# A change to a kernel

A Trainium2 kernel in raw Bass. Each change is traced through the code before it is run; then its result is given, and at the end why.

## The inputs

From the reference program:

~~~python
kernel_name = 'mk_decoder_postln_d1_seqx_r4_c3e902'
~~~

The reference program's inputs, by name, type and shape:

~~~text
x: float32 [8, 256, 512]
ctx_2048: float32 [8, 256, 512]
L0_attn_slope_rate: float32 [16, 1, 1]
L0_attn_Wqkv: float32 [6144, 512]
L0_attn_Wg: float32 [2048, 512]
L0_attn_norm_w: float32 [2048]
L0_attn_Wo: float32 [512, 2048]
L0_xattn_time_decay: float32 [512]
L0_xattn_time_first: float32 [512]
L0_ffn_w_fc: float32 [2048, 512]
L0_ffn_w_proj: float32 [512, 2048]
~~~

## The kernel

This version passes the check below. Parts that the changes do not touch are left out, as marked.

~~~python
from contextlib import ExitStack
import concourse.bass as bass
from concourse import mybir
P = 128
F32 = mybir.dt.float32
F32R = mybir.dt.float32r
F16 = mybir.dt.float16
ALU = mybir.AluOpType
ACT = mybir.ActivationFunctionType
AX_X = mybir.AxisListType.X
BATCH, SEQ, HID = 8, 256, 512
TOKENS = BATCH * SEQ
HEADS, DH = 16, 128
INNER = 2048
KT = HID // P
FT = INNER // P
GT = 512
GROUPS = TOKENS // GT
TILES = TOKENS // P
BT = SEQ // P
PROJ = 4
UNITS = HEADS * GROUPS
CHUNKS = 16
CW = KT * INNER * 2 // CHUNKS
LN_EPS = 1e-5
FFN_EPS = 1e-6
RMS_EPS = 1.1920928955078125e-07
X_SCALE = 64.0
H_SCALE = 8.0
ABS_HEADS = 4
TERN_HEADS = 8
def decoder_layer(nc, x_t, x_rows, ctx_t, w_heads, slopes, norm_w, decay, first, w_ffn, out):
    with ExitStack() as ctx:
        def sem(name):
            return ctx.enter_context(nc.semaphore(name))
        def sb(name, shape, dt=F32, stack=ctx):
            return stack.enter_context(nc.sbuf_tensor(name, shape, dt))
        bank = [ctx.enter_context(nc.psum_tensor(f"bank{i}", [P, 512], F32)) for i in range(8)]
# ... lines 39 to 65 left out
        NORMS = NX, NR, NH, NO = range(4)
# ... lines 67 to 96 left out
        gated = sb("gated", [P, GT], F32, att)
        u_hi = sb("u_hi", [P, GT], F32R, att)
        u_lo = sb("u_lo", [P, GT], F32R, att)
        o_sq = sb("o_sq", [P, GT], F32, att)
        w_raw = sb("w_raw", [P, CW], F32, att)
        dist_i = o_sq[:, 0:SEQ].bitcast(mybir.dt.int32)
        att.close()
        ffn = ExitStack()
        x_in = sb("x_in", [P, BT, HID], F32, ffn)
        x1 = sb("x1", [P, BT, HID], F32, ffn)
        key = sb("key", [P, 2, KT, SEQ], F32, ffn)
        val = sb("val", [P, KT, SEQ], F32, ffn)
        xq_hi = sb("xq_hi", [P, BT, KT, P], F16, ffn)
        xq_lo = sb("xq_lo", [P, BT, KT, P], F16, ffn)
        x2 = sb("x2", [P, 2, BT, HID], F32, ffn)
        ek1 = sb("ek1", [P, KT, SEQ], F32, ffn)
        ek2 = sb("ek2", [P, KT, SEQ], F32, ffn)
        num = sb("num", [P, KT, SEQ], F32, ffn)
        den = sb("den", [P, KT, SEQ], F32, ffn)
        aa = sb("aa", [P, KT, SEQ], F32, ffn)
        bb = sb("bb", [P, KT, SEQ], F32, ffn)
        hid_sq = sb("hid_sq", [P, INNER], F32, ffn)
        t1 = sb("t1", [P, KT, SEQ], F32, ffn)
        t2 = sb("t2", [P, KT, SEQ], F32, ffn)
        col_sum = sb("col_sum", [P, HID], F32, ffn)
        hid = sb("hid", [P, BT, INNER], F32, ffn)
        hq_hi = sb("hq_hi", [P, BT, FT, P], F16, ffn)
        hq_lo = sb("hq_lo", [P, BT, FT, P], F16, ffn)
        sc_x = sb("sc_x", [P, BT], F32, ffn)
        sc_fc = sb("sc_fc", [P, BT], F32, ffn)
        sc_pr = sb("sc_pr", [P, BT], F32, ffn)
        hsum = sb("hsum", [P, BT, 4], F32, ffn)
        hsum_dump = sb("hsum_dump", [P, 4], F32, ffn)
        nmean = sb("nmean", [P, BT], F32, ffn)
        hssq = sb("hssq", [P, BT], F32, ffn)
        y_out = sb("y_out", [P, BT, HID], F32, ffn)
        ffn.close()
        slopes_in, small_in = sem("slopes_in"), sem("small_in")
        xraw_in = [sem(f"xraw_in{i}") for i in range(KT + GROUPS - 1)]
        wq_in, wraw_in, woraw_in = sem("wq_in"), sem("wraw_in"), sem("woraw_in")
        fraw_in = sem("fraw_in")
        x_hi_ok, x_lo_ok, x_zeroed = sem("x_hi_ok"), sem("x_lo_ok"), sem("x_zeroed")
        wsplit_hi, wsplit = sem("wsplit_hi"), sem("wsplit")
        wo_scaled, wo_hi_ok, wo_split = sem("wo_scaled"), sem("wo_hi_ok"), sem("wo_split")
        pool_const, dist_ok, dve_const = sem("pool_const"), sem("dist_ok"), sem("dve_const")
        decay_exp, decays_ok, ident_ok = sem("decay_exp"), sem("decays_ok"), sem("ident_ok")
        tri_ok = sem("tri_ok")
        projected, evacuated = sem("projected"), sem("evacuated")
# ... lines 145 to 151 left out
        abs_ok, abs_two_ok, gamma_ok = sem("abs_ok"), sem("abs_two_ok"), sem("gamma_ok")
        thr_ok, picked, terned = sem("thr_ok"), sem("picked"), sem("terned")
        sq_total, rms_in_ok, rms_ok = sem("sq_total"), sem("rms_in_ok"), sem("rms_ok")
        xin_in, ctx_in = sem("xin_in"), sem("ctx_in")
        dec_exp, ew_ok, states0 = sem("dec_exp"), sem("ew_ok"), sem("states0")
        bias_ok, aa0_ok = sem("bias_ok"), sem("aa0_ok")
        dstep = sem("dstep")
        var_ok = [sem(f"var_ok{k}") for k in NORMS]
        rstd_ok = [sem(f"rstd_ok{k}") for k in NORMS]
        x1_ok, x1_turned, key_ok = sem("x1_ok"), sem("x1_turned"), sem("key_ok")
        ek1_ok, ek2_ok, bv_ok, ev_ok = sem("ek1_ok"), sem("ek2_ok"), sem("bv_ok"), sem("ev_ok")
        den_ok, num_ok = sem("den_ok"), sem("num_ok")
        inv_ok, y_ok = sem("inv_ok"), sem("y_ok")
        scans_ok, r_ok, r_turned, x2_ok = sem("scans_ok"), sem("r_ok"), sem("r_turned"), sem("x2_ok")
        xq_turned, xqh_ok, xql_ok = sem("xq_turned"), sem("xqh_ok"), sem("xql_ok")
        fc_done, gelu_ok, mean_ok = sem("fc_done"), sem("gelu_ok"), sem("mean_ok")
        hsq_ok = sem("hsq_ok")
        shift_ok = [sem(f"shift_ok{k}") for k in NORMS]
        hq_turned, hqh_ok, hql_ok = sem("hq_turned"), sem("hqh_ok"), sem("hql_ok")
        col_done, col_ok = sem("col_done"), sem("col_ok")
        pr_done, pr_read, scfc_ok, out_ok, stored = sem("pr_done"), sem("pr_read"), sem("scfc_ok"), sem("out_ok"), sem("stored")
        PJ = bank[0:2]
        SC = bank[2:4]
        OT, VT = bank[4], bank[5]
        YB = bank[6:8]
        Q, K, V, G = range(PROJ)
        TR = bank[0:2]
        FC = bank[2:4]
        HT = bank[4:6]
        PR = bank[6:8]
        block = ctx.enter_context(nc.Block())
        def first_keys(t):
            return t[:, :].rearrange("p (b j) -> p b j", b=2)[:, :, 0:P]
        def wait(eng, s, value):
            if not isinstance(value, int) or value > 0:
                eng.wait_ge(s, value)
        @block.sync
        def _(sp):
# ... lines 190 to 205 left out
            def load_wo(h):
                sp.wait_ge(wsplit, PROJ * h + 1)
                sp.dma_start(raw[:, 0, :], w_heads[h, :, PROJ, :]).then_inc(woraw_in, 16)
            def load_next_head(h, after):
                sp.wait_ge(wo_split, h + 1)
                sp.dma_start(raw[:, :, :], w_heads[after, :, 0:PROJ, :]).then_inc(wraw_in, 16)
            def load_ffn(read, count, chunk):
                sp.wait_ge(read, count)
                sp.dma_start(w_raw[:, :], w_ffn[chunk, :, :]).then_inc(fraw_in, 16)
            def load_head_a(h, after, chunks):
                load_wo(h)
                load_ffn(abs_ok, 4 * h - 3, chunks[0])
                load_next_head(h, after)
                for i in range(1, 4):
                    load_ffn(abs_ok, 4 * h - 3 + i, chunks[i])
# ... lines 221 to 237 left out
            def load_rows(b):
                wait(sp, x1_ok, BT * b)
                sp.dma_start(x_in[:, :, :], x_rows[b, :, :, :]).then_inc(xin_in, 16)
            def load_ctx(b):
                wait(sp, ev_ok, b)
                sp.dma_start(val[:, :, :], ctx_t[b, :, :, :]).then_inc(ctx_in, 16)
            def store(b):
                sp.wait_ge(out_ok, BT * b + BT)
                sp.dma_start(out[b, :, :, :], y_out[:, :, :]).then_inc(stored, 16)
            sp.wait_ge(projected, PROJ * (UNITS - 3))
            load_rows(0)
# ... lines 249 to 265 left out
        def _(pe):
# ... lines 267 to 307 left out
            def turn_v(u):
                pe.wait_ge(evacuated, PROJ * u + V + 1)
                wait(pe, v_ready, u)
                for t in range(KT):
                    last = nc.tensor.transpose(VT[:, t * P:(t + 1) * P], v_t[:, t * P:(t + 1) * P], ident[:, :])
                last.then_inc(v_turned, 1)
# ... lines 314 to 322 left out
            def square_totals(g0, g1):
                for t in range(KT * g0, KT * g1):
                    last = mm(VT[:, t:t + 1], sq_sum[:, t // 4, (t % 4) * P:(t % 4 + 1) * P], ones[:, 0:1],
                              start=True, stop=True)
                last.then_inc(sq_total, 1)
# ... lines 328 to 336 left out
            def unit(h, g, lag1=True, lag2=True, fresh=False, final=False, turn=False):
                u = GROUPS * h + g
                before2 = h if g >= 2 else h - 1
                if lag1:
                    scores(u - 1, 0)
                    scores(u - 1, 1)
                if final:
                    pe.wait_ge(sq_added, UNITS - 3)
                    pe.wait_ge(v_ready, UNITS - 2)
                    square_totals(0, 1)
                project(h, g, Q, fresh)
                if turn:
                    pe.wait_ge(masked, 2 * u)
                    turn_x1(0, SC)
                if lag2:
                    output(before2, u - 2, 0)
                    output(before2, u - 2, 1)
                project(h, g, K)
                if lag2:
                    output(before2, u - 2, 2)
                    output(before2, u - 2, 3)
                project(h, g, V)
                if lag1:
                    mix(u - 1)
                project(h, g, G)
                if final:
                    pe.wait_ge(rms_in_ok, 1)
                turn_v(u)
# ... lines 365 to 379 left out
            def turn_back(b, keys):
                pe.wait_ge(r_ok, 2 * b + 2)
                pe.wait_ge(key_ok, 2 * keys)
                for t in range(BT):
                    for ct in range(KT):
                        last = nc.tensor.transpose(TR[t][:, ct * P:(ct + 1) * P], num[:, ct, t * P:(t + 1) * P],
                                                   ident[:, :])
                last.then_inc(r_turned, 1)
# ... lines 388 to 418 left out
            def proj(b, t, j0=0, j1=4):
# ... lines 420 to 430 left out
                if j1 == 4:
                    last.then_inc(pr_done, 1)
            def row(b, s, first=False, next_row=True, second_row=True):
                for f in range(4):
                    fc(b, 0, f)
                if first:
                    pe.wait_ge(sq_added, UNITS)
                    pe.wait_ge(v_ready, UNITS)
                    square_totals(1, GROUPS)
                    pe.wait_ge(gate_done, UNITS)
                    pe.wait_ge(squared, UNITS)
                elif second_row:
                    turn_x1(b + 2, TR, BT * b + BT)
                for f in range(4):
                    fc(b, 1, f)
                    if first and f == 1:
                        pe.wait_ge(rms_in_ok, 2)
                    turn_h(b, 0, f)
                if first:
                    pe.wait_ge(y_added, 4 * UNITS)
                proj(b, 0, 0, 2)
                if next_row:
                    turn_back(b + 1, b + 3 if second_row and not first else b + 2)
                turn_h(b, 1, 0)
                turn_h(b, 1, 1)
                proj(b, 0, 2, 4)
                turn_h(b, 1, 2)
                turn_h(b, 1, 3)
                if next_row:
                    turn_x2(b + 1, 1 - s)
                if first:
                    turn_x1(b + 2, TR, 2 * BT)
                proj(b, 1)
# ... lines 464 to 471 left out
            U = UNITS
# ... lines 473 to 498 left out
        def _(act):
            fn = nc.scalar.activation
            def decay(h):
                wait(act, masked, 2 * GROUPS * (h - 1))
                fn(decays[:, bass.ds(h & 1, 1), :], dist[:, :], ACT.Exp,
                   scale=neg_slope[:, bass.ds(h, 1)]).then_inc(decay_exp, 1)
            def split_x(g, kt):
                act.wait_ge(xraw_in[kt] if g == 0 else xraw_in[KT + g - 1], 16)
                fn(x_hi[:, g, kt, :], resid[:, 4 * g + kt, :], ACT.Copy).then_inc(x_hi_ok, 1)
            def evacuate(u, j):
                act.wait_ge(projected, PROJ * u + j + 1)
# ... lines 510 to 519 left out
                if j == G:
                    fn(dst, src, ACT.Tanh, scale=0.5).then_inc(evacuated, 1)
                else:
                    fn(dst, src, ACT.Silu).then_inc(evacuated, 1)
            def square(u):
                act.wait_ge(gate_done, u + 1)
                wait(act, sq_added, u)
                fn(o_sq[:, :], OT[:, :], ACT.Square).then_inc(squared, 1)
            def split_q(u):
                act.wait_ge(evacuated, PROJ * u + Q + 1)
                fn(q_hi[:, :], q_t[:, :], ACT.Copy).then_inc(q_hi_ok, 1)
            def split_k(u):
                act.wait_ge(evacuated, PROJ * u + K + 1)
                fn(k_hi[:, :, :], first_keys(k_t), ACT.Copy).then_inc(k_hi_ok, 1)
            def split_probs(u):
                for b in range(2):
                    act.wait_ge(masked_off, 2 * u + b + 1)
                    fn(p_hi[:, b, :], probs[:, b, 0:SEQ], ACT.Copy).then_inc(p_hi_ok, 1)
            def copy_v(u):
                act.wait_ge(v_turned, u + 1)
                wait(act, mixed, u)
                fn(v_hi[:, :, :], first_keys(VT), ACT.Copy).then_inc(v_hi_ok, 1)
                fn(v_r[:, :, :], VT[:, :].rearrange("p (a b) -> p a b", a=KT), ACT.Copy).then_inc(v_ready, 1)
            def copy_key(b, s, turned):
                act.wait_ge(x1_turned, b + 1)
                wait(act, r_ok, 2 * b - 2)
                for c in range(2):
                    fn(key[:, s, 2 * c:2 * c + 2, :], turned[c][:, :].rearrange("p (a b) -> p a b", a=2),
                       ACT.Copy).then_inc(key_ok, 1)
            def exps1(b, s):
                act.wait_ge(key_ok, 2 * b + 2)
                wait(act, bv_ok, b)
                wait(act, scans_ok, 2 * KT * b - KT)
                for c in range(KT):
                    fn(ek1[:, c, :], key[:, s, c, :], ACT.Exp,
                       bias=u_neg[:, c:c + 1]).then_inc(ek1_ok, 1)
            def exps2(b, s):
                wait(act, den_ok, b)
                wait(act, ev_ok, b)
                for c in range(KT):
                    fn(ek2[:, c, :], key[:, s, c, :], ACT.Exp,
                       bias=u_min[:, c:c + 1]).then_inc(ek2_ok, 1)
            def unit(h, g, lag1=True, split=None, first_row=False):
                u = GROUPS * h + g
                for j in (Q, K, V):
                    evacuate(u, j)
                    if j == Q:
                        split_q(u)
                        if lag1:
                            split_probs(u - 1)
                        if first_row:
                            copy_key(0, 0, SC)
                            act.wait_ge(bias_ok, 2)
                            exps1(0, 0)
                            exps2(0, 0)
                    if j == K:
                        split_k(u)
                    if j == K and split:
                        for kt in range(KT):
                            split_x(split, kt)
                if lag1:
                    square(u - 1)
                evacuate(u, G)
                copy_v(u)
# ... lines 584 to 588 left out
            for g in range(GROUPS):
                unit(0, g, g >= 1, split=g + 1 if g < GROUPS - 1 else None)
                if g == 1:
                    decay(1)
                    act.wait_ge(small_in, 16 * 3)
                    fn(exp_dec[:, :], dec[:, :], ACT.Exp).then_inc(dec_exp, 1)
                    act.wait_ge(dec_exp, 1)
                    fn(ew[:, :], exp_dec[:, :], ACT.Exp, scale=-1.0).then_inc(ew_ok, 1)
            with act.Fori(1, HEADS - 1) as h:
                for g in range(GROUPS):
# ... lines 599 to 603 left out
            def split_x2(b):
                for t in range(BT):
                    act.wait_ge(xq_turned, BT * b + t + 1)
                    fn(xq_hi[:, t, :, :], FC[t][:, :].rearrange("p (a b) -> p a b", a=KT), ACT.Copy,
                       scale=X_SCALE).then_inc(xqh_ok, 1)
            def gelu(b, t, f):
                n = BT * b + t
                if f == 0:
                    wait(act, hq_turned, 4 * (n - 1))
                act.wait_ge(fc_done, 4 * n + f + 1)
                fn(hid[:, t, f * 512:(f + 1) * 512], FC[f % 2][:, :], ACT.Gelu, scale=sc_fc[:, t:t + 1],
                   accum_out=hsum[:, t, f:f + 1]).then_inc(gelu_ok, 1)
            def mean(b, t):
                n = BT * b + t
                act.wait_ge(gelu_ok, 4 * n + 4)
                wait(act, pr_read, n - 1)
                fn(hsum_dump[:, :], hsum[:, t, :], ACT.Identity, scale=-1.0 / INNER,
                   accum_out=nmean[:, t:t + 1]).then_inc(mean_ok, 1)
            def variance(b, t):
                n = BT * b + t
                act.wait_ge(mean_ok, n + 1)
                fn(hid_sq[:, :], hid[:, t, :], ACT.Square, bias=nmean[:, t:t + 1],
                   accum_out=hssq[:, t:t + 1]).then_inc(hsq_ok, 1)
            def result_norm(b):
                act.wait_ge(shift_ok[NO], b + 1)
                for t in range(BT):
                    fn(y_out[:, t, :], y_out[:, t, :], ACT.Identity, scale=rstd[:, NO, t:t + 1],
                       bias=nshift[:, NO, t:t + 1]).then_inc(out_ok, 1)
            def second_norm(b, s):
                act.wait_ge(shift_ok[NR], b + 1)
                for t in range(BT):
                    fn(x2[:, s, t, :], TR[t][:, :], ACT.Identity, scale=rstd_r[:, 0, t:t + 1],
                       bias=nshift[:, NR, t:t + 1]).then_inc(x2_ok, 1)
            def input_norm(b):
                act.wait_ge(shift_ok[NX], b - 1)
                for t in range(BT):
                    fn(x1[:, t, :], x1[:, t, :], ACT.Identity, scale=rstd[:, NX, t:t + 1],
                       bias=nshift[:, NX, t:t + 1]).then_inc(x1_ok, 1)
            def split_h(b, t, j):
                n = BT * b + t
                if j == 0:
                    wait(act, pr_done, n - 1)
                act.wait_ge(hq_turned, 4 * n + j + 1)
                fn(hq_hi[:, t, 4 * j:4 * j + 4, :], HT[j % 2][:, :].rearrange("p (a b) -> p a b", a=4),
                   ACT.Identity, scale=h_scale[:, 0:1]).then_inc(hqh_ok, 1)
            def row(b, s, first=False, next_row=True, second_row=True):
                if second_row and not first:
                    input_norm(b + 2)
                act.wait_ge(scfc_ok, b + 1)
                for f in range(4):
                    gelu(b, 0, f)
                mean(b, 0)
                if second_row and not first:
                    copy_key(b + 2, s, TR)
                for f in range(4):
                    gelu(b, 1, f)
                    split_h(b, 0, f)
                    if f == 0:
                        variance(b, 0)
                mean(b, 1)
                variance(b, 1)
                if not first:
                    result_norm(b - 1)
                split_h(b, 1, 0)
                split_h(b, 1, 1)
                if second_row and not first:
                    exps1(b + 2, s)
                if next_row:
                    second_norm(b + 1, 1 - s)
                if first:
                    input_norm(b + 2)
                split_h(b, 1, 2)
                split_h(b, 1, 3)
                if next_row:
                    split_x2(b + 1)
                if first:
                    copy_key(b + 2, s, TR)
                    exps1(b + 2, s)
                if second_row:
                    exps2(b + 2, s)
            split_probs(UNITS - 1)
            copy_key(1, 1, TR)
            exps1(1, 1)
            exps2(1, 1)
            square(UNITS - 1)
            second_norm(0, 0)
            split_x2(0)
            row(0, 0, first=True)
            with act.Fori(0, (BATCH - 4) // 2) as i:
                row(2 * i + 1, 1)
                row(2 * i + 2, 0)
            row(BATCH - 3, 1)
            row(BATCH - 2, 0, second_row=False)
            row(BATCH - 1, 1, next_row=False, second_row=False)
            result_norm(BATCH - 1)
        @block.vector
        def _(dve):
            v = nc.vector
            stt, tt, ts = v.scalar_tensor_tensor, v.tensor_tensor, v.tensor_scalar
            def split_w(h, j):
                if isinstance(h, int) and h == 0 and j == Q:
# ... lines 705 to 711 left out
                tt(w_lo[:, j, :, :], raw[:, j, :].rearrange("p (a b) -> p a b", a=KT),
                   w_hi[:, j, :, :].bitcast(F32), ALU.subtract).then_inc(wsplit, 1)
            def split_wo(h):
                dve.wait_ge(woraw_in, 16 * h + 16)
# ... lines 716 to 719 left out
                dve.wait_ge(wo_hi_ok, h + 1)
                tt(wo_lo[:, :], raw[:, 0, :], wo_hi[:, :].bitcast(F32), ALU.subtract).then_inc(wo_split, 1)
            def mask(h, u, b):
                dve.wait_ge(scored, 2 * u + b + 1)
                wait(dve, mixed, u)
                hh = bass.ds(h & 1, 1)
                tt(probs[:, b, 0:SEQ], SC[b][:, 0:SEQ], decays[:, hh, :], ALU.mult).then_inc(masked_off, 1)
                tt(probs[:, b, SEQ:SEQ + P], SC[b][:, SEQ:SEQ + P], decays[:, hh, 0:P], ALU.mult).then_inc(masked, 1)
            def split_q(u):
                dve.wait_ge(q_hi_ok, u + 1)
                wait(dve, scored, 2 * u)
                tt(q_lo[:, :], q_t[:, :], q_hi[:, :].bitcast(F32), ALU.subtract).then_inc(q_split, 1)
            def split_k(u):
                dve.wait_ge(k_hi_ok, u + 1)
                tt(k_lo[:, :, :], first_keys(k_t), k_hi[:, :, :].bitcast(F32), ALU.subtract).then_inc(k_split, 1)
            def split_v(u):
                dve.wait_ge(v_ready, u + 1)
                tt(v_lo[:, :, :], v_r[:, :, :].rearrange("p (b j) f -> p b j f", b=2)[:, :, 0, :],
                   v_hi[:, :, :].bitcast(F32), ALU.subtract).then_inc(v_split, 1)
            def split_probs(u):
                for b in range(2):
                    dve.wait_ge(p_hi_ok, 2 * u + b + 1)
                    tt(p_lo[:, b, :], probs[:, b, 0:SEQ], p_hi[:, b, :].bitcast(F32),
                       ALU.subtract).then_inc(p_split, 1)
            def add_y(u, g, t):
                dve.wait_ge(y_done, 4 * u + t + 1)
                if t == 0:
                    wait(dve, y_added, 4 * u)
                tt(resid[:, 4 * g + t, :], resid[:, 4 * g + t, :], YB[t % 2][:, :], ALU.add).then_inc(y_added, 1)
            def gate(u):
                dve.wait_ge(mixed, u + 1)
                dve.wait_ge(evacuated, PROJ * u + G + 1)
                stt(gated[:, :], g_t[:, :], 1.0, OT[:, :], ALU.add, ALU.mult).then_inc(gate_done, 1)
                wait(dve, y_done, 4 * u)
                dve.wait_ge(gate_done, u + 1)
                v.tensor_copy(u_hi[:, :], gated[:, :]).then_inc(u_hi_ok, 1)
                dve.wait_ge(u_hi_ok, u + 1)
                tt(u_lo[:, :], gated[:, :], u_hi[:, :].bitcast(F32), ALU.subtract).then_inc(u_ok, 1)
            def split_x(g, kt):
                dve.wait_ge(x_hi_ok, KT * g + kt + 1)
                tt(x_lo[:, g, kt, :], resid[:, 4 * g + kt, :], x_hi[:, g, kt, :].bitcast(F32),
                   ALU.subtract).then_inc(x_lo_ok, 1)
            def unit(h, g, lag1=True, lag2=True, split=None, final=False, first_row=False):
                u = GROUPS * h + g
                h1 = h if g >= 1 else h - 1
                if g == 1:
                    dve.wait_ge(decays_ok, h + 1)
                if lag1:
                    mask(h1, u - 1, 0)
                    mask(h1, u - 1, 1)
                    split_v(u - 1)
                if g == 0 and lag1:
                    split_w(h, G)
                if lag2:
                    add_y(u - 2, (g - 2) % GROUPS, 0)
                    add_y(u - 2, (g - 2) % GROUPS, 1)
                if lag1:
                    split_probs(u - 1)
                split_q(u)
                if first_row:
                    input_sum(1)
                    dve.wait_ge(states0, 1)
                    bb_states(0)
                    early_input_norm(1)
                if lag2:
                    add_y(u - 2, (g - 2) % GROUPS, 2)
                    add_y(u - 2, (g - 2) % GROUPS, 3)
                split_k(u)
                if split:
                    for kt in range(KT):
                        split_x(split, kt)
                if final:
                    mean_squares(0, 1)
                    dve.wait_ge(rms_ok, 1)
                    input_sum(0)
                    early_input_norm(0)
                if lag1:
                    gate(u - 1)
# ... lines 798 to 824 left out
                def magnitude(g):
                    c = 4 * h - 4 + g
                    dve.wait_ge(fraw_in, 16 * c + 16)
                    v.tensor_reduce(abs_sum[:, bass.ds(c, 1)], w_raw[:, :], axis=AX_X, op=ALU.add,
                                    apply_absolute_value=True).then_inc(abs_ok, 1)
                head(h, magnitude)
            dve.wait_ge(abs_ok, CHUNKS)
            v.tensor_reduce(abs_two[:, :], abs_sum[:, :].rearrange("p (a b) -> p a b", a=2), axis=AX_X,
                            op=ALU.add).then_inc(abs_two_ok, 1)
            dve.wait_ge(gamma_ok, 1)
            half_n = 0.5 / (HID * INNER)
            for k in range(2):
                cols = thr[:, k, :].rearrange("p (a b) -> p a b", a=2)
                src = SC[0][:, 0:2].rearrange("p (a b) -> p a b", b=1).broadcast_to([P, 2, CHUNKS // 2])
                sign = (1.0, -1.0)[k]
                ts(cols, src, sign * half_n, sign * 0.5 * FFN_EPS, ALU.mult, ALU.add).then_inc(thr_ok, 1)
            n_w = HID * INNER
            ts(w_fc_scale[:, :], SC[0][:, 0:1], -1.0 / (n_w * X_SCALE), None, ALU.mult).then_inc(thr_ok, 1)
            ts(h_inv[:, :], SC[0][:, 0:1], 1.0 / (n_w * H_SCALE), FFN_EPS / H_SCALE, ALU.mult,
               ALU.add).then_inc(thr_ok, 1)
            dve.wait_ge(thr_ok, 4)
            v.reciprocal(h_scale[:, :], h_inv[:, :]).then_inc(thr_ok, 1)
            ts(w_pr_scale[:, :], SC[0][:, 1:2], -1.0 / n_w, h_inv[:, 0:1], ALU.mult, ALU.mult).then_inc(thr_ok, 1)
            dve.wait_ge(thr_ok, 6)
            def ternarise(c):
                cc = bass.ds(c, 1)
                dve.wait_ge(fraw_in, 16 * (CHUNKS + c) + 16)
                ts(tern[:, cc, :], w_raw[:, :], thr[:, 0, cc], None, ALU.is_gt).then_inc(picked, 1)
                dve.wait_ge(picked, c + 1)
                stt(tern[:, cc, :], w_raw[:, :], thr[:, 1, cc], tern[:, cc, :], ALU.is_lt, ALU.subtract).then_inc(terned, 1)
            h0 = ABS_HEADS + 1
            with dve.Fori(h0, h0 + TERN_HEADS) as h:
# ... lines 857 to 860 left out
                def __init__(self):
                    self.base, self.n = 0, 0
                def next(self):
                    self.n += 1
                    return self.base + self.n
            steps = Count()
            def link(ins):
                ins.then_inc(dstep, 1)
                dve.wait_ge(dstep, steps.next())
            def step(ins):
                ins.then_inc(dstep, 1)
                return steps.next()
            def after(value):
                dve.wait_ge(dstep, value)
            def bn(k, t, src):
                return step(v.bn_stats(stats[:, k, t, :], src))
            def aggregate(k, t):
                after(step(v.bn_aggr(mv[:, k, t, :], stats[:, k, t, :])))
            def variances(k, eps):
                aggregate(k, 0)
                step(ts(var_e[:, k, 0:1], mv[:, k, 0, 1:2], eps, None, ALU.add))
                aggregate(k, 1)
                ts(var_e[:, k, 1:2], mv[:, k, 1, 1:2], eps, None, ALU.add).then_inc(var_ok[k], 1)
            def shift(k, b):
                dve.wait_ge(rstd_ok[k], b + 1)
                stt(nshift[:, k, :], mv[:, k, :, 0], -1.0, rstd[:, k, :], ALU.mult, ALU.mult).then_inc(shift_ok[k], 1)
            def input_sum(b):
                dve.wait_ge(xin_in, 16 * b + 16)
                wait(dve, x1_turned, b)
                for t in range(BT):
                    i = bass.ds(BT * b + t, 1)
                    last = step(stt(x1[:, t, :], resid[:, i, :], rms[:, i], x_in[:, t, :], ALU.mult, ALU.add))
                after(last)
                after(bn(NX, 0, x1[:, 0, :]))
                bn(NX, 1, x1[:, 1, :])
                variances(NX, LN_EPS)
            def early_input_norm(b):
                dve.wait_ge(rstd_ok[NX], b + 1)
                for t in range(BT):
                    ts(x1[:, t, :], x1[:, t, :], mv[:, NX, t, 0:1], rstd[:, NX, t:t + 1], ALU.subtract,
                       ALU.mult).then_inc(x1_ok, 1)
            def bb_state(b, c):
                v.tensor_tensor_scan(bb[:, c, 1:SEQ], ew[:, c:c + 1].broadcast_to([P, SEQ - 1]), ek1[:, c, 0:SEQ - 1], 0.0,
                                     ALU.mult, ALU.add).then_inc(scans_ok, 1)
            def bb_states(b):
                dve.wait_ge(ek1_ok, KT * b + KT)
                for c in range(KT):
                    bb_state(b, c)
            def aa_states(b):
                dve.wait_ge(bv_ok, b + 1)
                for c in range(KT):
                    v.tensor_tensor_scan(aa[:, c, 1:SEQ], ew[:, c:c + 1].broadcast_to([P, SEQ - 1]), t1[:, c, 0:SEQ - 1], 0.0,
                                         ALU.mult, ALU.add).then_inc(scans_ok, 1)
            def invert(b, half):
                if half == 0:
                    dve.wait_ge(den_ok, b + 1)
                c = slice(2 * half, 2 * half + 2)
                v.reciprocal(den[:, c, :], den[:, c, :]).then_inc(inv_ok, 1)
            def split_x2(b):
                for t in range(BT):
                    dve.wait_ge(xqh_ok, BT * b + t + 1)
                    stt(xq_lo[:, t, :, :], FC[t][:, :].rearrange("p (a b) -> p a b", a=KT), X_SCALE, xq_hi[:, t, :, :],
                        ALU.mult, ALU.subtract).then_inc(xql_ok, 1)
            def split_h(b, t, j):
                dve.wait_ge(hqh_ok, 4 * (BT * b + t) + j + 1)
                stt(hq_lo[:, t, 4 * j:4 * j + 4, :], HT[j % 2][:, :].rearrange("p (a b) -> p a b", a=4),
                    h_scale[:, 0:1], hq_hi[:, t, 4 * j:4 * j + 4, :], ALU.mult, ALU.subtract).then_inc(hql_ok, 1)
            def second_stats(b):
                dve.wait_ge(r_turned, b + 1)
                after(bn(NR, 0, TR[0][:, :]))
                bn(NR, 1, TR[1][:, :])
                for t in range(BT):
                    aggregate(NR, t)
                    step(ts(var_r[:, 0, t:t + 1], mv[:, NR, t, 1:2], LN_EPS, None, ALU.add))
                    last = ts(var_r[:, 1, t:t + 1], mv[:, NR, t, 1:2], 1.0 + FFN_EPS, FFN_EPS * LN_EPS, ALU.mult,
                              ALU.add)
                    if t == 0:
                        step(last)
                last.then_inc(var_ok[NR], 1)
            def second_shift(b):
                dve.wait_ge(rstd_ok[NR], b + 1)
                stt(nshift[:, NR, :], mv[:, NR, :, 0], -1.0, rstd_r[:, 0, :], ALU.mult,
                    ALU.mult).then_inc(shift_ok[NR], 1)
                return step(tt(sc_x[:, :], var_r[:, 0, :], rstd_r[:, 0, :], ALU.mult))
            def fc_scale(b, root):
                after(root)
                link(tt(sc_x[:, :], sc_x[:, :], rstd_r[:, 1, :], ALU.mult))
                wait(dve, gelu_ok, 4 * BT * b)
                ts(sc_fc[:, :], sc_x[:, :], w_fc_scale[:, 0:1], None, ALU.mult).then_inc(scfc_ok, 1)
            def result(b, t, s):
                n = BT * b + t
                dve.wait_ge(pr_done, n + 1)
                dve.wait_ge(mean_ok, n + 1)
                if t == 0:
                    wait(dve, stored, 16 * b)
                stt(y_out[:, t, :], col_sum[:, :], nmean[:, t:t + 1], PR[t][:, :], ALU.mult,
                    ALU.add).then_inc(pr_read, 1)
                dve.wait_ge(pr_read, n + 1)
                return step(stt(y_out[:, t, :], y_out[:, t, :], sc_pr[:, t:t + 1], x2[:, s, t, :], ALU.mult, ALU.add))
            def row(b, s, first=False, next_row=True, second_row=True, third_row=True):
                if not first:
                    summed = result(b - 1, 1, 1 - s)
                if next_row:
                    invert(b + 1, 0)
                if not first:
                    after(summed)
                    bn(NO, 1, y_out[:, 1, :])
                    variances(NO, LN_EPS)
                if next_row:
                    invert(b + 1, 1)
                split_h(b, 0, 0)
                if next_row:
                    aa_states(b + 1)
                split_h(b, 0, 1)
                if not first:
                    shift(NO, b - 1)
                split_h(b, 0, 2)
                split_h(b, 0, 3)
                if third_row and not first:
                    input_sum(b + 3)
                if next_row:
                    second_stats(b + 1)
                split_h(b, 1, 0)
                if next_row:
                    root = second_shift(b + 1)
                if third_row and not first:
                    shift(NX, b + 3)
                if first:
                    shift(NX, b + 2)
                split_h(b, 1, 1)
                if next_row:
                    fc_scale(b + 1, root)
                dve.wait_ge(hsq_ok, BT * b + BT)
                ts(var_e[:, NH, :], hssq[:, :], 1.0 / INNER, FFN_EPS, ALU.mult, ALU.add).then_inc(var_ok[NH], 1)
                if second_row and not first:
                    bb_states(b + 2)
                split_h(b, 1, 2)
                split_h(b, 1, 3)
                if next_row:
                    split_x2(b + 1)
                dve.wait_ge(rstd_ok[NH], b + 1)
                link(ts(sc_pr[:, :], rstd[:, NH, :], w_pr_scale[:, 0:1], None, ALU.mult))
                after(result(b, 0, s))
                bn(NO, 0, y_out[:, 0, :])
                if first:
                    bb_states(b + 2)
                    input_sum(b + 3)
                    shift(NX, b + 3)
            def mean_squares(g0, g1):
                n = 1 if g0 == 0 else 2
                dve.wait_ge(sq_total, n)
                c = slice(KT * g0, KT * g1)
                ts(rms_in[:, c], VT[:, c], 1.0 / INNER, RMS_EPS, ALU.mult, ALU.add).then_inc(rms_in_ok, 1)
            def scale_columns():
                dve.wait_ge(col_done, 1)
                ts(col_sum[:, :], FC[1][:, :], h_scale[:, 0:1], None, ALU.mult).then_inc(col_ok, 1)
            ts(u_neg[:, :], fst[:, :], -1.0, 0.0, ALU.mult, ALU.min).then_inc(bias_ok, 1)
            ts(u_min[:, :], fst[:, :], 0.0, None, ALU.min).then_inc(bias_ok, 1)
            dve.wait_ge(ew_ok, 1)
            head(HEADS - 1, lambda g: None)
            U = UNITS
            mask(HEADS - 1, U - 1, 0)
            mask(HEADS - 1, U - 1, 1)
            split_v(U - 1)
            split_probs(U - 1)
            invert(0, 0)
            for t in range(2):
                add_y(U - 2, (U - 2) % GROUPS, t)
            invert(0, 1)
            aa_states(0)
            for t in range(2, 4):
                add_y(U - 2, (U - 2) % GROUPS, t)
            scale_columns()
            gate(U - 1)
            bb_states(1)
            second_stats(0)
            root = second_shift(0)
            fc_scale(0, root)
            for t in range(2):
                add_y(U - 1, (U - 1) % GROUPS, t)
            split_x2(0)
            for t in range(2, 4):
                add_y(U - 1, (U - 1) % GROUPS, t)
            mean_squares(1, GROUPS)
            dve.wait_ge(rms_ok, 2)
            dve.wait_ge(y_added, 4 * UNITS)
            dve.wait_ge(col_ok, 1)
# ... lines 1048 to 1066 left out
        def _(pool):
            g_ = nc.gpsimd
            g_.memset(ident[:, :], 0.0).then_inc(pool_const, 1)
            g_.memset(ones[:, :], 1.0).then_inc(pool_const, 1)
            g_.memset(ones16[:, :], 1.0).then_inc(pool_const, 1)
            g_.memset(neg_half[:, :], -0.5).then_inc(pool_const, 1)
            g_.memset(sq_sum[:, :, :], 0.0).then_inc(pool_const, 1)
            g_.iota(dist_i, [[1, SEQ]], 0, -1).then_inc(dist_ok, 1)
            pool.wait_ge(dist_ok, 1)
            g_.tensor_scalar(dist[:, :], dist_i, 0.0, None, ALU.max).then_inc(dist_ok, 1)
            pool.wait_ge(pool_const, 5)
            g_.affine_select(out=ident[:, :], in_=ident[:, :], compare_op=ALU.not_equal, fill=1.0, base=0,
                             pattern=[[-1, P]], channel_multiplier=1).then_inc(ident_ok, 1)
            g_.affine_select(out=tri[:, :], in_=ones[:, :], compare_op=ALU.is_ge, fill=0.0, base=0,
                             pattern=[[1, P]], channel_multiplier=-1).then_inc(tri_ok, 1)
            pool.wait_ge(tri_ok, 1)
            def cut_decay(h):
                pool.wait_ge(decay_exp, h + 1)
                d = decays[:, bass.ds(h & 1, 1), 0:P]
                g_.tensor_tensor(d, d, tri[:, :], ALU.mult).then_inc(decays_ok, 1)
            def clear(g):
                pool.wait_ge(x_lo_ok, KT * (g + 1))
                g_.memset(resid[:, 4 * g:4 * g + 4, :], 0.0).then_inc(x_zeroed, 1)
            def add_squares(u, g):
                pool.wait_ge(squared, u + 1)
                wait(pool, sq_added, u - GROUPS + 1)
                g_.tensor_tensor(sq_sum[:, g, :], sq_sum[:, g, :], o_sq[:, :], ALU.add).then_inc(sq_added, 1)
            cut_decay(0)
            for g in range(GROUPS):
# ... lines 1096 to 1107 left out
            def rms_root(g0, g1):
                pool.wait_ge(rms_in_ok, 1 if g0 == 0 else 2)
                c = slice(KT * g0, KT * g1)
                g_.tensor_tensor(rms[:, c], rms_in[:, c], neg_half[:, c], ALU.pow).then_inc(rms_ok, 1)
            rms_root(0, 1)
            def root(k, b):
                pool.wait_ge(var_ok[k], b + 1)
                g_.tensor_tensor(rstd[:, k, :], var_e[:, k, :], neg_half[:, 0:BT], ALU.pow).then_inc(rstd_ok[k], 1)
            def second_root(b):
                pool.wait_ge(var_ok[NR], b + 1)
                g_.tensor_tensor(rstd_r[:, :, :], var_r[:, :, :], neg_half[:, 0:2 * BT].rearrange("p (a b) -> p a b", a=2),
                                 ALU.pow).then_inc(rstd_ok[NR], 1)
            def weighted(b):
                pool.wait_ge(ctx_in, 16 * b + 16)
                pool.wait_ge(ek1_ok, KT * b + KT)
                wait(pool, scans_ok, 2 * KT * b)
                g_.tensor_tensor(t1[:, :, :], ek1[:, :, :], val[:, :, :], ALU.mult).then_inc(bv_ok, 1)
                g_.tensor_copy(aa[:, :, 0:1], val[:, :, 0:1]).then_inc(aa0_ok, 1)
            def weighted_now(b):
                pool.wait_ge(ek2_ok, KT * b + KT)
                g_.tensor_tensor(t2[:, :, :], ek2[:, :, :], val[:, :, :], ALU.mult).then_inc(ev_ok, 1)
            def numerator(b):
                wait(pool, r_turned, b)
                pool.wait_ge(scans_ok, 2 * KT * (b + 1))
                pool.wait_ge(aa0_ok, b + 1)
                pool.wait_ge(ev_ok, b + 1)
                g_.tensor_tensor(num[:, :, :], aa[:, :, 0:SEQ], t2[:, :, :], ALU.add).then_inc(num_ok, 1)
            def denominator(b):
                pool.wait_ge(scans_ok, 2 * KT * b + KT)
                pool.wait_ge(ek2_ok, KT * b + KT)
                g_.tensor_tensor(den[:, :, :], bb[:, :, 0:SEQ], ek2[:, :, :], ALU.add).then_inc(den_ok, 1)
            def fraction(b, s, half):
                c = slice(2 * half, 2 * half + 2)
                pool.wait_ge(inv_ok, 2 * b + half + 1)
                pool.wait_ge(num_ok, b + 1)
                g_.tensor_tensor(num[:, c, :], num[:, c, :], den[:, c, :], ALU.mult).then_inc(y_ok, 1)
                pool.wait_ge(y_ok, 2 * b + half + 1)
                g_.tensor_tensor(num[:, c, :], num[:, c, :], key[:, s, c, :], ALU.add).then_inc(r_ok, 1)
            def row(b, s, first=False, next_row=True, second_row=True, third_row=True):
                if not first:
                    root(NO, b - 1)
                if next_row:
                    numerator(b + 1)
                    fraction(b + 1, 1 - s, 0)
                    fraction(b + 1, 1 - s, 1)
                if third_row and not first:
                    root(NX, b + 3)
                if next_row:
                    second_root(b + 1)
                root(NH, b)
                if second_row:
                    weighted(b + 2)
                    denominator(b + 2)
                    weighted_now(b + 2)
                if first:
                    root(NX, b + 3)
            root(NX, 0)
            add_squares(UNITS - 3, 1)
            pool.wait_ge(projected, PROJ * (UNITS - 1))
            g_.memset(bb[:, :, 0:1], 1.0).then_inc(states0, 1)
            root(NX, 1)
            denominator(0)
            pool.wait_ge(wo_split, HEADS)
            weighted(0)
            weighted_now(0)
            add_squares(UNITS - 2, GROUPS - 2)
            numerator(0)
            fraction(0, 0, 0)
            fraction(0, 0, 1)
            second_root(0)
            add_squares(UNITS - 1, GROUPS - 1)
            rms_root(1, GROUPS)
            root(NX, 2)
            weighted(1)
            denominator(1)
            weighted_now(1)
            row(0, 0, first=True)
            with pool.Fori(0, (BATCH - 4) // 2) as i:
                row(2 * i + 1, 1)
                row(2 * i + 2, 0)
            row(BATCH - 3, 1, third_row=False)
            row(BATCH - 2, 0, second_row=False, third_row=False)
            row(BATCH - 1, 1, next_row=False, second_row=False, third_row=False)
            root(NO, BATCH - 1)
def kernel(x, ctx_2048, L0_attn_slope_rate, L0_attn_Wqkv, L0_attn_Wg, L0_attn_norm_w, L0_attn_Wo,
           L0_xattn_time_decay, L0_xattn_time_first, L0_ffn_w_fc, L0_ffn_w_proj):
    import numpy as np
    import concourse.bacc as bacc
    from concourse.bass_utils import run_bass_kernel_spmd
    def tiled(w_t):
        return w_t.reshape(-1, P, w_t.shape[1]).transpose(1, 0, 2)
    x = np.asarray(x)
    x_t = tiled(x.reshape(TOKENS, HID).T).reshape(P, KT, GROUPS, GT).transpose(0, 2, 1, 3)
    x_rows = x.reshape(BATCH, BT, P, HID).transpose(0, 2, 1, 3)
    ctx_t = np.asarray(ctx_2048).reshape(BATCH, SEQ, KT, P).transpose(0, 3, 2, 1)
    qkv = np.asarray(L0_attn_Wqkv).reshape(HEADS, 3, DH, KT, P).transpose(0, 4, 1, 3, 2)
    gate = np.asarray(L0_attn_Wg).reshape(HEADS, 1, DH, KT, P).transpose(0, 4, 1, 3, 2)
    wo = np.asarray(L0_attn_Wo).T.reshape(HEADS, P, 1, HID)
    w_heads = np.concatenate([qkv.reshape(HEADS, P, 3, HID), gate.reshape(HEADS, P, 1, HID), wo], axis=2)
    slopes = np.broadcast_to(np.asarray(L0_attn_slope_rate).reshape(1, HEADS), (P, HEADS))
# ... lines 1208 to 1217 left out
    args = {k: nc.dram_tensor(k, a.shape, F32, kind="ExternalInput").ap() for k, a in laid.items()}
    out = nc.dram_tensor("out", (BATCH, P, BT, HID), F32, kind="ExternalOutput").ap()
# ... lines 1220 to 1224 left out
~~~

## The check

Each version is built for the chip and then run in the instruction-level simulator with its race detector on. The run must end, and the outputs must be finite and agree with the reference within bounds. A version can fail by a data race, a semaphore race, a deadlock, NaN or inf, wrong values, a read of memory that it has not written, or a refusal by the build. The simulator fills memory that was never written with NaN and refuses most reads of bytes that still belong to an earlier tile.

## Change 1, to the kernel above

~~~diff
--- before.py
+++ after.py
@@ -106,8 +106,7 @@
         x1 = sb("x1", [P, BT, HID], F32, ffn)
         key = sb("key", [P, 2, KT, SEQ], F32, ffn)
         val = sb("val", [P, KT, SEQ], F32, ffn)
-        xq_hi = sb("xq_hi", [P, BT, KT, P], F16, ffn)
-        xq_lo = sb("xq_lo", [P, BT, KT, P], F16, ffn)
+        rec = sb("rec", [P, KT, SEQ], F32, ffn)
         x2 = sb("x2", [P, 2, BT, HID], F32, ffn)
         ek1 = sb("ek1", [P, KT, SEQ], F32, ffn)
         ek2 = sb("ek2", [P, KT, SEQ], F32, ffn)
@@ -115,7 +114,9 @@
         den = sb("den", [P, KT, SEQ], F32, ffn)
         aa = sb("aa", [P, KT, SEQ], F32, ffn)
         bb = sb("bb", [P, KT, SEQ], F32, ffn)
-        hid_sq = sb("hid_sq", [P, INNER], F32, ffn)
+        xq_hi = sb("xq_hi", [P, BT, KT, P], F16, ffn)
+        xq_lo = sb("xq_lo", [P, BT, KT, P], F16, ffn)
+        y_out = sb("y_out", [P, BT, HID], F32, ffn)
         t1 = sb("t1", [P, KT, SEQ], F32, ffn)
         t2 = sb("t2", [P, KT, SEQ], F32, ffn)
         col_sum = sb("col_sum", [P, HID], F32, ffn)
@@ -129,7 +130,7 @@
         hsum_dump = sb("hsum_dump", [P, 4], F32, ffn)
         nmean = sb("nmean", [P, BT], F32, ffn)
         hssq = sb("hssq", [P, BT], F32, ffn)
-        y_out = sb("y_out", [P, BT, HID], F32, ffn)
+        hid_sq = sb("hid_sq", [P, INNER], F32, ffn)
         ffn.close()
         slopes_in, small_in = sem("slopes_in"), sem("small_in")
         xraw_in = [sem(f"xraw_in{i}") for i in range(KT + GROUPS - 1)]
@@ -161,7 +162,8 @@
         x1_ok, x1_turned, key_ok = sem("x1_ok"), sem("x1_turned"), sem("key_ok")
         ek1_ok, ek2_ok, bv_ok, ev_ok = sem("ek1_ok"), sem("ek2_ok"), sem("bv_ok"), sem("ev_ok")
         den_ok, num_ok = sem("den_ok"), sem("num_ok")
-        inv_ok, y_ok = sem("inv_ok"), sem("y_ok")
+        ln_ok, inv_ok, y_ok = sem("ln_ok"), sem("inv_ok"), sem("y_ok")
+        miss_ok, neg_ok = sem("miss_ok"), sem("neg_ok")
         scans_ok, r_ok, r_turned, x2_ok = sem("scans_ok"), sem("r_ok"), sem("r_turned"), sem("x2_ok")
         xq_turned, xqh_ok, xql_ok = sem("xq_turned"), sem("xqh_ok"), sem("xql_ok")
         fc_done, gelu_ok, mean_ok = sem("fc_done"), sem("gelu_ok"), sem("mean_ok")
@@ -559,6 +561,14 @@
                 for c in range(KT):
                     fn(ek2[:, c, :], key[:, s, c, :], ACT.Exp,
                        bias=u_min[:, c:c + 1]).then_inc(ek2_ok, 1)
+            def exp_ln_tables():
+                nc.scalar.preload_act_table_set('natural_log_exp_and_others')
+            def invert(b):
+                act.wait_ge(den_ok, b + 1)
+                wait(act, y_ok, 2 * b)
+                fn(rec[:, :, :], den[:, :, :], ACT.Ln).then_inc(ln_ok, 1)
+                act.wait_ge(ln_ok, b + 1)
+                fn(rec[:, :, :], rec[:, :, :], ACT.Exp, scale=-1.0).then_inc(inv_ok, 1)
             def unit(h, g, lag1=True, split=None, first_row=False):
                 u = GROUPS * h + g
                 for j in (Q, K, V):
@@ -647,6 +657,8 @@
                 fn(hq_hi[:, t, 4 * j:4 * j + 4, :], HT[j % 2][:, :].rearrange("p (a b) -> p a b", a=4),
                    ACT.Identity, scale=h_scale[:, 0:1]).then_inc(hqh_ok, 1)
             def row(b, s, first=False, next_row=True, second_row=True):
+                if next_row:
+                    invert(b + 1)
                 if second_row and not first:
                     input_norm(b + 2)
                 act.wait_ge(scfc_ok, b + 1)
@@ -667,6 +679,7 @@
                 split_h(b, 1, 0)
                 split_h(b, 1, 1)
                 if second_row and not first:
+                    exp_ln_tables()
                     exps1(b + 2, s)
                 if next_row:
                     second_norm(b + 1, 1 - s)
@@ -678,10 +691,13 @@
                     split_x2(b + 1)
                 if first:
                     copy_key(b + 2, s, TR)
+                    exp_ln_tables()
                     exps1(b + 2, s)
                 if second_row:
                     exps2(b + 2, s)
             split_probs(UNITS - 1)
+            exp_ln_tables()
+            invert(0)
             copy_key(1, 1, TR)
             exps1(1, 1)
             exps2(1, 1)
@@ -911,11 +927,11 @@
                 for c in range(KT):
                     v.tensor_tensor_scan(aa[:, c, 1:SEQ], ew[:, c:c + 1].broadcast_to([P, SEQ - 1]), t1[:, c, 0:SEQ - 1], 0.0,
                                          ALU.mult, ALU.add).then_inc(scans_ok, 1)
-            def invert(b, half):
-                if half == 0:
-                    dve.wait_ge(den_ok, b + 1)
+            def correct(b, half):
                 c = slice(2 * half, 2 * half + 2)
-                v.reciprocal(den[:, c, :], den[:, c, :]).then_inc(inv_ok, 1)
+                dve.wait_ge(miss_ok, b + 1)
+                dve.wait_ge(y_ok, 2 * b + half + 1)
+                stt(num[:, c, :], den[:, c, :], -2.0, num[:, c, :], ALU.add, ALU.mult).then_inc(neg_ok, 1)
             def split_x2(b):
                 for t in range(BT):
                     dve.wait_ge(xqh_ok, BT * b + t + 1)
@@ -961,17 +977,17 @@
                 if not first:
                     summed = result(b - 1, 1, 1 - s)
                 if next_row:
-                    invert(b + 1, 0)
+                    aa_states(b + 1)
                 if not first:
                     after(summed)
                     bn(NO, 1, y_out[:, 1, :])
                     variances(NO, LN_EPS)
-                if next_row:
-                    invert(b + 1, 1)
                 split_h(b, 0, 0)
                 if next_row:
-                    aa_states(b + 1)
+                    correct(b + 1, 0)
                 split_h(b, 0, 1)
+                if next_row:
+                    correct(b + 1, 1)
                 if not first:
                     shift(NO, b - 1)
                 split_h(b, 0, 2)
@@ -1023,15 +1039,13 @@
             mask(HEADS - 1, U - 1, 1)
             split_v(U - 1)
             split_probs(U - 1)
-            invert(0, 0)
-            for t in range(2):
-                add_y(U - 2, (U - 2) % GROUPS, t)
-            invert(0, 1)
             aa_states(0)
-            for t in range(2, 4):
+            for t in range(4):
                 add_y(U - 2, (U - 2) % GROUPS, t)
             scale_columns()
             gate(U - 1)
+            correct(0, 0)
+            correct(0, 1)
             bb_states(1)
             second_stats(0)
             root = second_shift(0)
@@ -1136,28 +1150,36 @@
                 pool.wait_ge(scans_ok, 2 * KT * b + KT)
                 pool.wait_ge(ek2_ok, KT * b + KT)
                 g_.tensor_tensor(den[:, :, :], bb[:, :, 0:SEQ], ek2[:, :, :], ALU.add).then_inc(den_ok, 1)
-            def fraction(b, s, half):
+            def miss(b):
+                pool.wait_ge(inv_ok, b + 1)
+                g_.tensor_tensor(den[:, :, :], den[:, :, :], rec[:, :, :], ALU.mult).then_inc(miss_ok, 1)
+            def fraction(b, half):
                 c = slice(2 * half, 2 * half + 2)
-                pool.wait_ge(inv_ok, 2 * b + half + 1)
                 pool.wait_ge(num_ok, b + 1)
-                g_.tensor_tensor(num[:, c, :], num[:, c, :], den[:, c, :], ALU.mult).then_inc(y_ok, 1)
-                pool.wait_ge(y_ok, 2 * b + half + 1)
-                g_.tensor_tensor(num[:, c, :], num[:, c, :], key[:, s, c, :], ALU.add).then_inc(r_ok, 1)
+                g_.tensor_tensor(num[:, c, :], num[:, c, :], rec[:, c, :], ALU.mult).then_inc(y_ok, 1)
+            def add_key(b, s, half):
+                c = slice(2 * half, 2 * half + 2)
+                pool.wait_ge(neg_ok, 2 * b + half + 1)
+                g_.tensor_tensor(num[:, c, :], key[:, s, c, :], num[:, c, :], ALU.subtract).then_inc(r_ok, 1)
             def row(b, s, first=False, next_row=True, second_row=True, third_row=True):
+                if next_row:
+                    miss(b + 1)
+                    numerator(b + 1)
                 if not first:
                     root(NO, b - 1)
                 if next_row:
-                    numerator(b + 1)
-                    fraction(b + 1, 1 - s, 0)
-                    fraction(b + 1, 1 - s, 1)
+                    fraction(b + 1, 0)
+                    fraction(b + 1, 1)
+                    add_key(b + 1, 1 - s, 0)
+                    add_key(b + 1, 1 - s, 1)
                 if third_row and not first:
                     root(NX, b + 3)
                 if next_row:
                     second_root(b + 1)
                 root(NH, b)
                 if second_row:
+                    denominator(b + 2)
                     weighted(b + 2)
-                    denominator(b + 2)
                     weighted_now(b + 2)
                 if first:
                     root(NX, b + 3)
@@ -1171,16 +1193,19 @@
             weighted(0)
             weighted_now(0)
             add_squares(UNITS - 2, GROUPS - 2)
+            miss(0)
             numerator(0)
-            fraction(0, 0, 0)
-            fraction(0, 0, 1)
+            fraction(0, 0)
+            fraction(0, 1)
+            add_key(0, 0, 0)
+            add_key(0, 0, 1)
+            denominator(1)
             second_root(0)
+            weighted(1)
+            weighted_now(1)
             add_squares(UNITS - 1, GROUPS - 1)
             rms_root(1, GROUPS)
             root(NX, 2)
-            weighted(1)
-            denominator(1)
-            weighted_now(1)
             row(0, 0, first=True)
             with pool.Fori(0, (BATCH - 4) // 2) as i:
                 row(2 * i + 1, 1)
~~~

### Trace

1. The hunks in order.
- SBUF: `rec` (4096 B) takes the place of `xq_hi`/`xq_lo`. These two and `y_out` take the old place of `hid_sq`, which moves to the end of the `ffn` stack.
- Semaphores: `ln_ok`, `miss_ok` and `neg_ok` are added. `inv_ok` now counts one per batch.
- : `exp_ln_tables` and `invert(b)` (Ln then Exp, `den` to `rec`) are added, both called in the prologue; in `row`, `invert` comes first and `exp_ln_tables` just before `exps1`.
- DVE: `invert` is removed and `correct(b, half)` added. `aa_states` moves to the front of `row`. In the prologue `correct(0, ·)` follows `gate(U - 1)`.
- Pool: `miss`, `fraction` without key, and `add_key` are added. `miss` and `numerator` go ahead of `root(NO)`, and `denominator` ahead of `weighted`. The prologue is reordered.

2. Offsets. Old: x_in 0, x1 4096, key 8192, val 16384, xq_hi 20480, xq_lo 22528, x2 24576. `rec` fills 20480 to 24576, so x2 through bb stay put. The old `hid_sq` took 8192 B; xq_hi + xq_lo + y_out take 2048 + 2048 + 4096 = 8192 B, so t1 onward stay put. The tail grows by 4096 B. The `ffn` total is about 117 KB. The `att` stack and the persistent buffers are left out, so no full total can be formed; the growth is small.

3. Does `rec` overwrite live attention data? Its first write is `invert(0)`, after ACT's `split_probs(UNITS - 1)`. By then ACT has passed `evacuate(U-1, G)`, a wait on `projected` of 4U, so every projection read is over. The buffer under offset 20480 is left out. Neighbours give a hint: `bb` at about 53 KB is written after `projected` reaches PROJ*(UNITS-1), and `t1` at 64 KB after `wo_split`. That fits two 32 KB x splits first and `raw` after them. Under that layout `rec` lies in group 2 of the first split, which is dead.

4. The new places of xq and `y_out`, 56 to 64 KB, would be group 3 of the other split. Their first writes wait for `xq_turned`, `xqh_ok` or `pr_done`, all after the last projection. `hid_sq` at the tail is first written by `variance(0,0)`, after `gelu(0,1,0)`, which needs `fc(0,1,0)`. PE issues that after `sq_added` of UNITS, `gate_done` and `squared`. `o_sq` and the u reads of earlier output matmuls are therefore finished.

5. ACT `invert`. Batch 0: `den_ok` 1, no y wait, Ln, wait `ln_ok` 1, Exp with scale -1, `inv_ok` 1. Batch 3: `den_ok` 4, `y_ok` 6. Batch 7: `den_ok` 8, `y_ok` 14. Can Ln(b) overwrite `rec` while `miss(b-1)` still reads it? Each Pool core takes instructions in turn over its own partitions, and `y_ok` 2b comes from the completion on all cores of `fraction(b-1,1)`, issued after `miss(b-1)`. Ordered.

6. Arithmetic. `rec` ≈ 1/d. `miss` makes den = d·rec. `correct` gives (d·rec − 2)·(n·rec), and `add_key` computes key minus that, which is key + n·rec·(2 − d·rec): one Newton step with the right sign. `den` is a sum of exponentials and a state, so Ln has a positive argument. The Trainium skill's page on activation LUTs says `natural_log_exp_and_others` holds both exp and ln; the step also shrinks the table error quadratically.

7. `den` ordering. Ln reads, Exp follows `ln_ok`, and `miss` waits `inv_ok` b+1, so its in-place write follows the read. `correct` waits `miss_ok` b+1. The next `denominator(b+1)` on Pool follows `add_key(b,1)`, which waits `neg_ok` 2b+2. In the prologue `denominator(1)` stands after `add_key(0, 0, 1)`. Closed.

8. `num` ordering. `numerator` waits `r_turned` b; `fraction` waits `num_ok`; `correct` waits `y_ok` 2b+half+1; `add_key` waits `neg_ok` 2b+half+1; `turn_back` waits `r_ok` 2b+2. Each semaphore has one incrementing engine. `copy_key(b)` waits `r_ok` 2b-2, which is `add_key(b-2, ·, 1)`, the last reader of that key slot.

9. DVE's removed `den_ok` wait. What did it protect? First, `bb_states(b+1)` overwrites `bb`, read by `denominator(b)`. Now `correct(b)` waits `miss_ok` b+1, which follows `denominator(b)` on Pool, and precedes `bb_states(b+1)` both in the prologue (`correct(0, 1)` then `bb_states(1)`) and in every row. Second, `aa_states(b+1)` overwrites `aa`, read by `numerator(b)`. It now runs before `correct` and waits only `bv_ok` b+2. Pool increments that in `weighted(b+1)`, after `numerator(b)`: in the prologue numerator(0) precedes weighted(1), in row b-1 numerator(b) precedes weighted(b+1). Closed.

10. `scans_ok` counts keep order: bb0 4, aa0 8, bb1 12, aa1 16, bb2 20. `denominator(1)` wants 12, `numerator(1)` 16, `denominator(2)` 20. `weighted(1)` wants 8 so `t1` is free; `t2` is rewritten by `weighted_now(1)` after `numerator(0)`, whose `num_ok` 1 Pool has waited for in `fraction(0, 0)`.

11. Prologue deadlock? `miss(0)` needs ACT `invert(0)`, which needs `den_ok` 1, issued earlier on Pool. `numerator(0)` needs `aa_states(0)`, which needs `weighted(0)`, earlier. `correct(0,0)` follows `scale_columns` and `gate(U - 1)`, so `r_ok` 2 now depends on `col_done` and `mixed` U. A cycle would arise if PE issued `turn_back(0)` before the last mix or the column sums. PE's prologue lines (within 473 to 498) and column_sums are left out; DVE's old order, `scale_columns`, gate, then `second_stats(0)`, fits the safe order but does not prove it.
`denominator(1)` needs `bb_states(1)` (after correct) and ek2 of batch 1, from ACT after `invert(0)`; its `ev_ok` 1 is earlier on Pool. `rms_root(1, GROUPS)` needs PE row 0, whose fc needs gelus behind ACT `invert(1)`; this wants `den_ok` 2 and `y_ok` 2, both now ahead of `rms_root`. No cycle.

12. Middle row b=3. ACT `invert(4)` wants `den_ok` 5 from Pool row 2, which waits `ek2_ok` 20 from the end of ACT row 2. Pool `miss(4)`, `numerator(4)` need `aa_states(4)`, which DVE issues after `result(2,1)` and before the variances. Then `root(NO,2)` needs those variances, issued before `correct(4,0)`. `correct` in turn needs `fraction`, after that root. `split_h(3,0,0)` precedes `correct(4,0)`, so ACT goes on. PE `turn_back(4)` needs `r_ok` 10, with `proj(3,0,0,2)` before it fed by split_h(3,0,·), whose later ones wait only for correct. No cycle. Last row: `next_row=False` skips invert, miss, correct and aa_states; counts end at batch 7.

13. Operands. Pool touches SBUF only. DVE `stt` takes two SBUF tensors starting at partition 0, float32, with immediate -2.0. ACT Ln and Exp work on [P, 4, 256] fp32. The call `preload_act_table_set` with a string is a builder method whose behaviour is not printed; the set name matches a shipped one. Three more semaphores are few, though the total is not visible.

14. Forecast. No printed line gives a race, a cycle or a wrong value. The riskiest new access is the early `aa_states(b+1)` write, closed by `dve.wait_ge(bv_ok, b + 1)` with Pool's numerator-before-weighted order. The residual doubts are PE's unprinted prologue order, the hidden underlay of `rec` and the preload call. A pass is expected.

Verdict before the run: it passes the check (chance of passing: 82 in 100).

### Result

The version passed the check. It also gave the right result on a Trainium2 chip.

## Why change 1 passed

A near version deadlocked:

~~~text
DeadlockException: Deadlock detected!
simulate(): machine quiescent with 40 timeline(s) still parked — deadlock:
  core 0 I-212: parked on SemWait { wait: SyncWait { sync_type: semaphore, id: 182, ant_name: Some("ev_ok"), wait_mode: sem_ge_imm, wait_value: Some(2), wait_reg: None }, receive_overhead_ns: 0 }
  core 0 I-2283: parked on SemWait { wait: SyncWait { sync_type: semaphore, id: 198, ant_name: Some("gelu_ok"), wait_mode: sem_ge_imm, wait_value: Some(1), wait_reg: None }, receive_overhead_ns: 29 }
~~~

From that version to this one:

~~~diff
--- before.py
+++ after.py
@@ -562,4 +562,6 @@
                     fn(ek2[:, c, :], key[:, s, c, :], ACT.Exp,
                        bias=u_min[:, c:c + 1]).then_inc(ek2_ok, 1)
+            def exp_ln_tables():
+                nc.scalar.preload_act_table_set('natural_log_exp_and_others')
             def invert(b):
                 act.wait_ge(den_ok, b + 1)
@@ -678,4 +680,5 @@
                 split_h(b, 1, 1)
                 if second_row and not first:
+                    exp_ln_tables()
                     exps1(b + 2, s)
                 if next_row:
@@ -689,8 +692,10 @@
                 if first:
                     copy_key(b + 2, s, TR)
+                    exp_ln_tables()
                     exps1(b + 2, s)
                 if second_row:
                     exps2(b + 2, s)
             split_probs(UNITS - 1)
+            exp_ln_tables()
             invert(0)
             copy_key(1, 1, TR)
@@ -1195,11 +1200,11 @@
             add_key(0, 0, 0)
             add_key(0, 0, 1)
+            denominator(1)
             second_root(0)
+            weighted(1)
+            weighted_now(1)
             add_squares(UNITS - 1, GROUPS - 1)
             rms_root(1, GROUPS)
             root(NX, 2)
-            denominator(1)
-            weighted(1)
-            weighted_now(1)
             row(0, 0, first=True)
             with pool.Fori(0, (BATCH - 4) // 2) as i:
~~~

The easiest place to break was the Pool prologue. ACT now opens row 0 with `invert(1)`, whose `act.wait_ge(den_ok, b + 1)` wants `den_ok` 2, ahead of every `gelu(0, 0, f)`. Only `denominator(1)` supplies that count.

In the near version `denominator(1)` stood after `rms_root(1, GROUPS)`, which gives this cycle:
- `rms_root` waits `rms_in_ok` 2 from DVE's `mean_squares(1, GROUPS)`.
- That needs PE's `square_totals(1, GROUPS)`, placed after the four `fc(b, 0, f)` of row 0.
- Those share the two banks of `FC`, so the later ones need ACT's gelus, and the gelus sit behind `invert(1)`.

The message fits. I-2283 waits for `gelu_ok` 1, likely an `fc` on PE, and no gelu has run. I-212 waits for `ev_ok` 2, likely `load_ctx(2)`; `weighted_now(1)` supplies that and also stood behind `rms_root`.

Here `denominator(1)` follows `add_key(0, 0, 1)`. Its inputs, `bb_states(1)` and `exps2(1, 1)`, need nothing of row 0. Before the change ACT waited for no more than `den_ok` 1 (in `exps2(1, 1)`) ahead of the gelus, since the reciprocal was on DVE, so the late place was harmless.

The table preloads also differ between the two versions, but they touch no count in this cycle. The deciding rule comes from the code: each engine runs its block in order, and a wait must not stand ahead of work its producer needs.

The trace in hindsight. Step 11 decided it with "both now ahead of `rms_root`": for `den_ok` 2 that is the order that the near version lacked, while `y_ok` 2 was ahead there too.

Two statements in step 12 are false:
- "`miss(4)`, `numerator(4)` need `aa_states(4)`": `miss(4)` waits only for `inv_ok` 5; of the two, only `numerator(4)` waits for `aa_states(4)`.
- "wait only for correct": DVE's later `split_h` calls also wait `hqh_ok`, and from `split_h(3, 0, 2)` on they stand behind `shift(NO, 2)` and its `rstd_ok[NO]` wait.

Neither changes the absence of a cycle. Steps 3 and 4 inferred the buffers underneath, step 11 left PE's prologue open, and step 13 the preload call and the semaphore total. The two passing runs settle these for this build.

To carry over. When a stage moves to another engine and stands ahead of that engine's old work, follow its new wait to its producer and check that nothing queued before the producer needs that old work, in the prologue as well as in the loop.
